# A change to a kernel

A Trainium2 kernel in raw Bass. Each change is traced through the code before it is run; then its result is given, and at the end why.

## The inputs

From the reference program:

~~~python
kernel_name = 'mk_macaron_d2_jaxref_r8_9b4be4'
~~~

The reference program's inputs, by name, type and shape:

~~~text
L0_attn_x: float32 [1, 2048, 128]
L0_attn_log_A: float32 [128, 64]
L0_attn_B_param: float32 [128, 64]
L0_attn_C_param: float32 [128, 64]
L0_attn_D_param: float32 [128]
L0_attn_log_dt: float32 [128]
L0_attn_ln_gamma: float32 [128]
L0_attn_ln_beta: float32 [128]
L0_attn_W_out: float32 [128, 128]
L0_attn_b_out: float32 [128]
L0_ffn_wqkv: float32 [2, 128, 1536]
L0_ffn_q_scale: float32 [2, 64]
L0_ffn_k_scale: float32 [2, 64]
L0_ffn_wo: float32 [2, 512, 128]
L0_ffn_ln_g: float32 [2, 128]
L0_ffn_ln_b: float32 [2, 128]
L0_ffn_w1: float32 [2, 128, 682]
L0_ffn_b1: float32 [2, 682]
L0_ffn_w2: float32 [2, 341, 128]
L0_ffn_b2: float32 [2, 128]
L1_attn_u_w: float32 [256, 128]
L1_attn_u_b: float32 [256]
L1_attn_v_w: float32 [256, 128]
L1_attn_v_b: float32 [256]
L1_attn_o_w: float32 [128, 256]
L1_attn_o_b: float32 [128]
L1_attn_t_zero: float32 [8, 1]
L1_attn_t_pos: float32 [8, 255]
L1_ffn_w_router: float32 [128, 8]
L1_ffn_w1: float32 [8, 128, 512]
L1_ffn_b1: float32 [8, 512]
L1_ffn_w2: float32 [8, 512, 128]
L1_ffn_b2: float32 [8, 128]
~~~

## The kernel

This version passes the check below. Parts that the changes do not touch are left out, as marked.

~~~python
from contextlib import ExitStack
import numpy as np
import concourse.bass as bass
from concourse import mybir
F32 = mybir.dt.float32
BF16 = mybir.dt.bfloat16
U32 = mybir.dt.uint32
ALU = mybir.AluOpType
ACT = mybir.ActivationFunctionType
AX = mybir.AxisListType
P = 128
T = 2048
DM = 128
C = 512
NCH = T // C
TILES = C // P
HEADS, DH, WIN = 8, 64, 64
HP = HEADS // 2
INNER = HEADS * DH
# ... lines 20 to 22 left out
L = 64
NL = T // L
NE, MH = 8, 512
MB = MH // P
# ... lines 27 to 32 left out
def shape_constants():
# ... lines 34 to 41 left out
    two = lambda a: np.concatenate([a, a], 1)
# ... lines 43 to 47 left out
    seen = np.where((k >= q) & (k <= q + WIN), 0.0, -1e30)
    tile = np.concatenate([np.roll(seen, WIN, 1), seen], 0)
    mask = np.tile(tile, (1, NCH * TILES))
    mask[:WIN, WIN:2 * WIN] = -1e30
    i = np.arange(P)
    ident = np.eye(P)
    centre = ident - 1.0 / DM
# ... lines 55 to 58 left out
    decays = taps + 1.0
    back = -(L - 1.0 - i[:, None] % L)
    expert = np.tile(np.arange(NE)[None, :], (P, 1))
    cols = [ident, centre, mean, heads, flip, taps, decays, expert, back,
            np.full((P, 1), LN_EPS), np.full((P, 1), 2.0 ** (SS_SHIFT - 84)),
            np.full((P, 1), 0.5 * SS_SHIFT * LN2), np.zeros((P, 1))]
    return rot, mask.astype(f), np.concatenate(cols, 1).astype(f)
NPRM_A, NPRM_M = 4, 9
WA_COLS = 3 * INNER + HP * DM + NPRM_A
WM_COLS = 2 * HID + 3 * DM + NPRM_M
# ... lines 69 to 75 left out
def macaron_kernel(nc, ins, out, stages="FSFMUM"):
    with ExitStack() as ctx:
# ... lines 78 to 88 left out
        X = cols(T)
# ... lines 90 to 92 left out
        WA, WM = cols(WA_COLS), cols(WM_COLS)
        CST = cols(5 * P + 2 * L + NE + 5)
        MASK = cols(T // 2).bitcast(BF16)
        IDENTB = cols(P // 2).bitcast(BF16)
        R = cols(2 * NE * MH)
        SSMP = cols(SSM_COLS + 2 * DM)
        work = top[0]
        ident, centre, mean, heads_sum, flip = [CST[:, k * P:(k + 1) * P] for k in range(5)]
        o = 5 * P
        taps, decays, expert_id = CST[:, o:o + L], CST[:, o + L:o + 2 * L], CST[:, o + 2 * L:o + 2 * L + NE]
        o += 2 * L + NE
        back, eps_c, tiny_c, unshift_c, zero_c = [CST[:, o + k:o + k + 1] for k in range(5)]
        w_qkv = WA[:, 0:3 * INNER]
        w_o = WA[:, 3 * INNER:3 * INNER + HP * DM].rearrange("p (h n) -> p h n", h=HP)
        prm_a = WA[:, WA_COLS - NPRM_A:WA_COLS]
# ... lines 108 to 119 left out
        rs, sq, lt, qf, pr, prt = [cols(2 * C).rearrange("p (b n) -> p b n", b=2) for _ in range(6)]
        KP = cols(2 * HP * (C + WIN)).rearrange("p (e h n) -> p e h n", e=2, h=HP)
        V = cols(TILES * HEADS * VW).rearrange("p (t h n) -> p t h n", t=TILES, h=HEADS)
        VS = cols(TILES * HEADS * VW).rearrange("p (t h n) -> p t h n", t=TILES, h=HEADS)
        ON = cols(TILES * INNER).rearrange("p (t n) -> p t n", t=TILES)
        OT = cols(HP * C).rearrange("p (h n) -> p h n", h=HP)
# ... lines 126 to 130 left out
        GL, HM = [cols(3 * C).rearrange("p (k n) -> p k n", k=3) for _ in range(2)]
        a_c, cb, edt, a_t, cb_t = log_a, prm_b, log_dt, log_a_t, prm_b_t
# ... lines 133 to 149 left out
        PB, WTS, OH, OH2, TOPV = [cols(T // P * NE).rearrange("p (t e) -> p t e", e=NE) for _ in range(5)]
# ... lines 151 to 156 left out
        TG = R.rearrange("p (d i) -> p d i", i=L)
# ... lines 158 to 160 left out
        kernel_dram = nc.dram_tensor("ssm_kernel", [P, 2 * L - 1], F32, kind="Internal")
        x_in, cst_in, rot_in, mask_in, ssm_in, kernel_out, toeplitz_in, e_in = [sem(n) for n in (
            "x_in", "cst_in", "rot_in", "mask_in", "ssm_in", "kernel_out", "toeplitz_in", "e_in")]
        wa_in, wm_in, hc_in, v_carry, v_shift, moe_w_in, moe_s_in, unit_in, x_out = [sem(n) for n in (
            "wa_in", "wm_in", "hc_in", "v_carry", "v_shift", "moe_w_in", "moe_s_in", "unit_in", "x_out")]
        table_dve, table_act, kt_prod, kt_weighed, kt_sum, kt_exp, kt_done, gt_prod, gt_exp, gt_done = [sem(n) for n in (
            "table_dve", "table_act", "kt_prod", "kt_weighed", "kt_sum", "kt_exp", "kt_done", "gt_prod", "gt_exp", "gt_done")]
        mask_done, pool_init, x_ffn, x_ssm, x_unit = [sem(n) for n in (
            "mask_done", "pool_init", "x_ffn", "x_ssm", "x_unit")]
# ... lines 170 to 181 left out
        proj, rotated, rot_sum, halo, no_keys, sq_done, ss_mm, ss_log, ss_rstd, unit_done = [sem(n) for n in (
            "proj", "rotated", "rot_sum", "halo", "no_keys", "sq_done", "ss_mm", "ss_log", "ss_rstd", "unit_done")]
        v_mm, v_evac, s_mm, s_max, s_sub, p_exp, pt_mm, pt_evac, o_mm, o_rec, o_norm = [sem(n) for n in (
            "v_mm", "v_evac", "s_mm", "s_max", "s_sub", "p_exp", "pt_mm", "pt_evac", "o_mm", "o_rec", "o_norm")]
        ot_mm, ot_evac, wo_mm = sem("ot_mm"), sem("ot_evac"), sem("wo_mm")
        ag_mm, gl_done, hm_done, w2_mm = sem("ag_mm"), sem("gl_done"), sem("hm_done"), sem("w2_mm")
        h_mm, h_gelu, o2_mm, o2_bias, o2_weighed, o2_acc, acc_mm, x_moe = [sem(n) for n in (
            "h_mm", "h_gelu", "o2_mm", "o2_bias", "o2_weighed", "o2_acc", "acc_mm", "x_moe")]
        def need(eng, s, n):
            eng.wait_ge(s, n + CREDIT)
        def give_credit(eng, mine):
            for s in mine:
                eng.sem_inc(s, CREDIT)
        plan, norms, seen = [], 0, {"F": 0, "S": 0, "M": 0, "U": 0}
        for kind in stages:
            plan.append((kind, norms, seen[kind]))
            norms += {"F": 3, "S": 2, "M": 1, "U": 1}[kind] * NCH
            seen[kind] += 1
        def x_whole(eng, k):
            if k == 0:
                eng.wait_ge(x_in, 16)
                return
            kind, _, run = plan[k - 1]
            if kind == "F":
                eng.wait_ge(x_ffn, run + 1)
            elif kind == "S":
                eng.wait_ge(x_ssm, NCH)
            elif kind == "M":
                need(eng, x_moe, NCH * (run + 1))
            else:
                eng.wait_ge(x_unit, NCH)
        def attention_steps(eng, call, d, step):
            count = 2 * NCH * call
            def run(steps, new, old):
                for t in steps:
                    def at(k):
                        chunk = new if t >= k else old
                        return chunk and ((t - k) % HEADS,) + chunk
                    step(t, at)
            run(range(HEADS), (0, d * NCH + count), None)
            with eng.Fori(0, NCH - 1) as i:
                run(range(HEADS), (i * C + C, d * NCH + i + (count + 1)), (i * C, d * NCH + i + count))
            run(range(DRAIN), None, ((NCH - 1) * C, d * NCH + (count + NCH - 1)))
        block = ctx.enter_context(nc.Block())
# ... lines 226 to 235 stand in the diff
                sp.dma_start(MW1, ins["mw1"]).then_inc(moe_w_in, 16)
                sp.dma_start(MW2, ins["mw2"]).then_inc(moe_w_in, 16)
            for k, (kind, norm0, run) in enumerate(plan):
                if kind == "F":
                    call = run
                    sp.wait_ge(pool_init, 3 * (call + 1))
                    need(sp, ln_out, norm0 + NCH)
                    def step(t, at):
                        if at(0):
                            u, c, g = at(0)
                            if u == 0:
                                need(sp, mlp_out, g + (1 - NCH))
                                need(sp, v_mm, g * TILES)
                                sp.dma_start(HC, YA[:, bass.ds(c, C)]).then_inc(hc_in, 16)
                            need(sp, copied, g * 8 + (u + 1))
                            for block in range(4):
                                to, frm = block * 32, (block ^ 1) * 32
                                sp.dma_start(SWAP[to:to + 32, u % 2], RAW[frm:frm + 32, u % 2]).then_inc(swap_in[u % 2], 16)
                    with sp.Fori(0, 2) as d:
                        attention_steps(sp, call, d, step)
                        need(sp, wo_mm, (d + (2 * call + 1)) * NCH)
                        sp.dma_start(WA, ins["wa"][bass.ds(d + 1, 1)].rearrange("o p n -> (o p) n")).then_inc(wa_in, 16)
                        need(sp, mlp_out, (d + (2 * call + 1)) * NCH)
                        sp.dma_start(WM, ins["wm"][bass.ds(d + 1, 1)].rearrange("o p n -> (o p) n")).then_inc(wm_in, 16)
                if kind == "S":
                    x_whole(sp, k)
                    sp.dma_start(E[0:L], ins["log_a_row"].partition_broadcast(L)).then_inc(e_in, 16)
                    sp.wait_ge(kt_done, 1)
                    sp.dma_start(kernel_dram.ap(), KC).then_inc(kernel_out, 16)
                    sp.wait_ge(kernel_out, 16)
                    sp.dma_start(TG[0:L], bass.AP(kernel_dram.ap().tensor, 0, [[1, L], [2 * L - 1, DM], [1, L]])).then_inc(toeplitz_in, 16)
                    if "M" in stages:
                        sp.wait_ge(x_ssm, NCH)
                        load_experts()
                if kind == "M":
                    if run == 0 and "S" not in stages:
                        load_experts()
                    x_whole(sp, k)
                    sp.dma_start(MB1, ins["mb1"]).then_inc(moe_s_in, 16)
                    sp.dma_start(MB2, ins["mb2"].partition_broadcast(P)).then_inc(moe_s_in, 16)
                    sp.dma_start(WR, ins["mwr"]).then_inc(moe_s_in, 16)
                if kind == "U":
                    x_whole(sp, k)
                    sp.dma_start(WU, ins["unit"]).then_inc(unit_in, 16)
            x_whole(sp, len(plan))
            sp.dma_start(out, X).then_inc(x_out, 16)
            sp.wait_ge(x_out, 16)
        @block.tensor
        def _(pe):
# ... lines 285 to 297 left out
            def attention(call, d):
# ... lines 299 to 317 left out
                def scores(h, c, g):
# ... lines 319 to 325 left out
                    mm(bk[:], IDENTB, MASK[:, bass.ds(c, C)], start=True, stop=False, skip_group_check=True)
# ... lines 327 to 334 left out
                def transpose_probs(h, c, g):
                    need(pe, p_exp, g * 8 + (h + 1))
                    need(pe, pt_evac, g * 8 + h)
                    for t in range(TILES):
                        last = nc.tensor.transpose(bank[5][:, t * P:(t + 1) * P], pr[:, h % 2, t * P:(t + 1) * P], ident)
# ... lines 340 to 351 left out
                def transpose_out(hp, g):
                    need(pe, o_norm, g * 8 + (2 * hp + 2))
                    if hp:
                        need(pe, ot_evac, g * HP + hp)
                    else:
                        need(pe, yb_ready, g)
                    for t in range(TILES):
                        last = nc.tensor.transpose(bank[7][:, t * P:(t + 1) * P], ON[:, t, hp * P:(hp + 1) * P], ident)
                    last.then_inc(ot_mm, 1)
                def output(g):
                    need(pe, ot_evac, g * HP + HP)
                    for hp in range(HP):
                        last = mm(bank[7][:], w_o[:, hp], OT[:, hp], start=(hp == 0), stop=(hp == HP - 1))
# ... lines 365 to 382 left out
                pe.wait_ge(wa_in, (d + (2 * call + 1)) * 16)
# ... lines 384 to 409 left out
            def ssm(norm0):
                need(pe, ln_out, norm0 + 2 * NCH)
                for q in range(8):
                    if q >= 4:
                        pe.wait_ge(u_evac, q - 3)
                    for k in range(4):
                        c = 4 * q + k
                        last = nc.tensor.transpose(bank[q % 4][0:L, k * P:(k + 1) * P], H2[:, c * L:(c + 1) * L], ident)
# ... lines 418 to 429 left out
                pe.wait_ge(gt_done, 4)
                for q in range(8):
# ... lines 432 to 435 left out
                    for k in range(16):
                        dd = 16 * q + k
                        last = mm(bank[q % 4][0:L, k * NL:(k + 1) * NL], TG[:, dd, :], UH[:, dd, :], start=True, stop=True)
# ... lines 439 to 447 left out
            def mixture(norm0, moe):
# ... lines 449 to 460 left out
                    need(pe, o2_bias, g * NE + (e - 1))
                    for t in range(TILES):
                        for j in range(MB):
                            last = mm(bank[4 + e % 2][:, t * P:(t + 1) * P], HB[:, e % 2, j, t * P:(t + 1) * P], MW2[:, e, j],
                                      start=(j == 0), stop=(j == MB - 1))
                    last.then_inc(o2_mm, 1)
                def transpose_sum(g):
                    need(pe, o2_acc, g * NE + NE)
                    need(pe, x_moe, g)
                    for t in range(TILES):
                        last = nc.tensor.transpose(bank[6][:, t * P:(t + 1) * P], ACC[:, t * P:(t + 1) * P], ident)
                    last.then_inc(acc_mm, 1)
                def chunk(c, g, before):
                    for e in range(NE):
                        hidden(e, c, g)
                        if e > 0:
                            if e == 1 and before is not None:
                                transpose_sum(before)
                            expert_out(e - 1, g)
                        elif before is not None:
                            expert_out(NE - 1, before)
                chunk(0, NCH * moe, None)
                with pe.Fori(0, NCH - 1) as i:
                    chunk(i * C + C, i + (NCH * moe + 1), i + NCH * moe)
                expert_out(NE - 1, NCH * moe + NCH - 1)
                transpose_sum(NCH * moe + NCH - 1)
            def unit(norm0):
                pe.wait_ge(unit_in, 16)
                for c in range(NCH):
                    pe.wait_ge(rms_sq, c + 1)
                    if c >= 2:
                        pe.wait_ge(rms_sqrt, c - 1)
                    mm(bank[6 + c % 2][:], mean, sq[:, c % 2], start=True, stop=True).then_inc(rms_mm, 1)
                for c in range(NCH):
                    pe.wait_ge(xn_done, c + 1)
                    for k in range(4):
                        if c:
                            pe.wait_ge(uv_silu, 4 * (c - 1) + k + 1)
                        mm(bank[k][:], WU[:, k * P:(k + 1) * P], H2[:, c * C:(c + 1) * C], start=True, stop=True).then_inc(uv_mm, 1)
                    pe.wait_ge(gated, 2 * c + 2)
                    if c >= 2:
                        pe.wait_ge(unit_sum, c - 1)
                    for k in range(2):
# ... lines 504 to 515 stand in the diff
                        norm(YB, n1, lambda c: need(pe, yb_ready, d * NCH + c + (2 * NCH * run + 1)))
                        mlp(run, d, n1)
                elif kind == "S":
                    norm(YB, norm0 + NCH, lambda c: need(pe, ln_out, c + (norm0 + 1)))
                    ssm(norm0)
                elif kind == "M":
                    mixture(norm0, run)
                elif kind == "U":
                    unit(norm0)
        @block.scalar
        def _(act):
            A = nc.scalar.activation
            give_credit(act, [v_carry, ln_sq, ln_log, ln_rstd, copied, sq_done, ss_log, ss_rstd, v_evac, p_exp, pt_evac,
                              ot_evac, gl_done, h_gelu])
            def log_exp_table():
                act.add_instruction(mybir.InstLoadActFuncSet(
                    act_func_set_id=LOG_EXP_SET, name=nc.get_next_instruction_name(),
                    engine=mybir.EngineType.Activation))
            def norm(n0):
                for c in range(NCH + 1):
                    if c < NCH:
                        need(act, ln_cen, n0 + (c + 1))
                        need(act, ln_var, n0 + (c - 1))
                        A(sq[:, c % 2], bank[c][:], ACT.Square).then_inc(ln_sq, 1)
                    if c:
                        need(act, ln_var, n0 + c)
                        need(act, ln_rstd, n0 + (c - 2))
                        A(lt[:, (c - 1) % 2], bank[3 + c][:], ACT.Ln, bias=eps_c).then_inc(ln_log, 1)
                        need(act, ln_log, n0 + c)
                        need(act, ln_out, n0 + (c - 2))
                        A(rs[:, (c - 1) % 2], lt[:, (c - 1) % 2], ACT.Exp, scale=-0.5, bias=zero_c).then_inc(ln_rstd, 1)
            def attention(call, d):
                def square(u, c, g):
                    need(act, proj, g * 8 + (u + 1))
                    need(act, rotated, g * 8 + (u - 1))
                    A(sq[:, 0], bank[u % 2][:], ACT.Square).then_inc(sq_done, 1)
                    A(RAW[:, u % 2], bank[u % 2][:], ACT.Copy).then_inc(copied, 1)
                def evacuate_v(c, g):
                    need(act, o_mm, g * 8)
                    A(VS[WIN:P, 0], V[WIN:P, TILES - 1], ACT.Copy).then_inc(v_carry, 1)
                    for t in range(TILES):
                        need(act, v_mm, g * TILES + (t + 1))
                        if t == TILES - 1:
                            need(act, v_carry, 2 * g + 1)
                        A(V[:, t, :, 0:DH], bank[3 + (t + PROJECT_V - SCORES) % 2][:].rearrange("p (h n) -> p h n", h=HEADS),
                          ACT.Copy).then_inc(v_evac, 1)
                    need(act, v_evac, g * TILES + TILES - 1)
                    A(VS[WIN:P, 1:TILES], V[WIN:P, 0:TILES - 1], ACT.Copy).then_inc(v_carry, 1)
                def inverse_norm(u, c, g):
                    need(act, ss_mm, g * 8 + (u + 1))
                    A(lt[:, 0], bank[2][:], ACT.Ln, scale=2.0 ** SS_SHIFT, bias=tiny_c).then_inc(ss_log, 1)
                    need(act, ss_log, g * 8 + (u + 1))
                    need(act, unit_done, g * 8 + (u - 1))
                    A(rs[:, u % 2], lt[:, 0], ACT.Exp, scale=-0.5, bias=unshift_c).then_inc(ss_rstd, 1)
                def exp(h, c, g):
                    need(act, s_sub, g * 8 + (h + 1))
                    A(pr[:, h % 2], pr[:, h % 2], ACT.Exp, bias=zero_c).then_inc(p_exp, 1)
                def evacuate_probs(h, c, g):
                    need(act, pt_mm, g * 8 + (h + 1))
                    A(prt[:, h % 2], bank[5][:], ACT.Copy).then_inc(pt_evac, 1)
                def evacuate_out(hp, g):
                    need(act, ot_mm, g * HP + (hp + 1))
                    A(OT[:, hp], bank[7][:], ACT.Copy).then_inc(ot_evac, 1)
                def step(t, at):
                    if at(0):
                        square(*at(0))
                    if at(PROBS):
                        exp(*at(PROBS))
                    if t == PROJECT_V and at(0):
                        evacuate_v(*at(0)[1:])
                    if at(0):
                        inverse_norm(*at(0))
                    if at(PAIR_OUT) and at(PAIR_OUT)[0] % 2 == 0:
                        evacuate_out(at(PAIR_OUT)[0] // 2, at(PAIR_OUT)[2])
                    if at(PROBS):
                        evacuate_probs(*at(PROBS))
                attention_steps(act, call, d, step)
            def mlp(call, d):
                with act.Fori(0, NCH) as i:
                    g = d * NCH + i + 2 * NCH * call
                    for j, (k0, m) in enumerate(HBLK):
                        need(act, ag_mm, g * 3 + (j + 1))
                        A(GL[0:m, j], bank[2 * j + 1][0:m, :], ACT.Gelu, bias=prm_m[0:m, 5 + j:6 + j]).then_inc(gl_done, 1)
            def small_tables():
                act.wait_ge(ssm_in, 16)
                A(a_c, log_a, ACT.Exp, bias=zero_c).then_inc(table_act, 1)
# ... lines 602 to 615 stand in the diff
                q4 = DM * NS // 4
                for q in range(4):
                    v = E[0:L, q * q4:(q + 1) * q4]
                    A(v, v, ACT.Exp, bias=zero_c[0:L]).then_inc(e_exp, 1)
                for q in range(4):
                    v = E[0:L, q * q4:(q + 1) * q4]
                    act.wait_ge(e_prod, q + 1)
                    A(v, v, ACT.Exp, scale=back[0:L], bias=zero_c[0:L]).then_inc(e_done, 1)
                for q in range(8):
                    act.wait_ge(u_mm, q + 1)
                    A(UH[0:L, :, 4 * q:4 * q + 4], bank[q % 4][0:L, :].rearrange("p (c d) -> p d c", d=DM),
                      ACT.Copy).then_inc(u_evac, 1)
                tables()
                act.wait_ge(state_mm, 8)
                for q in range(8):
                    act.wait_ge(y_mm, q + 1)
                    A(YS[0:L, :, 16 * q:16 * q + 16], bank[q % 4][0:L, :].rearrange("p (d c) -> p c d", c=NL),
                      ACT.Copy).then_inc(y_evac, 1)
                for q in range(NCH):
                    act.wait_ge(yt_mm, q + 1)
                    A(YT[:, q * C:(q + 1) * C], bank[4 + q][:], ACT.Copy).then_inc(yt_evac, 1)
            def mixture(moe):
                act.wait_ge(moe_s_in, 48 * (moe + 1))
                act.wait_ge(router_dve, ROUTER_STEPS * moe + 2)
                A(PB, PB, ACT.Exp, bias=zero_c).then_inc(router_exp, 1)
                with act.Fori(0, NCH) as i:
                    g = i + NCH * moe
                    for e in range(NE):
                        need(act, o2_mm, g * NE + (e - 1))
                        for j in range(MB):
                            need(act, h_mm, g * (NE * MB) + (e * MB + j + 1))
                            A(HB[:, e % 2, j], bank[j][:], ACT.Gelu_apprx_tanh,
                              bias=MB1[:, e * MB + j:e * MB + j + 1]).then_inc(h_gelu, 1)
            def unit(norm0):
                act.wait_ge(unit_in, 16)
                need(act, ln_out, norm0 + NCH)
                for c in range(NCH):
                    if c >= 2:
                        act.wait_ge(rms_mm, c - 1)
                    A(sq[:, c % 2], YB[:, c * C:(c + 1) * C], ACT.Square).then_inc(rms_sq, 1)
                for c in range(NCH):
                    act.wait_ge(rms_mm, c + 1)
                    A(H2[:, c * C:(c + 1) * C], bank[6 + c % 2][:], ACT.Sqrt, bias=zero_c).then_inc(rms_sqrt, 1)
                for c in range(NCH):
                    if c:
                        act.wait_ge(uo_mm, c)
                    for k in range(4):
                        act.wait_ge(uv_mm, 4 * c + k + 1)
# ... lines 664 to 672 stand in the diff
                        norm(d * NCH + (norm0 + NCH))
                        mlp(run, d)
                        log_exp_table()
                elif kind == "S":
                    norm(norm0 + NCH)
                    ssm(norm0)
                elif kind == "M":
                    mixture(run)
                    log_exp_table()
                elif kind == "U":
                    unit(norm0)
                    log_exp_table()
        @block.vector
        def _(dve):
            TT = nc.vector.tensor_tensor
            STT = nc.vector.scalar_tensor_tensor
            give_credit(dve, [v_shift, ln_mid, ln_out, mlp_out, yb_ready, rotated, unit_done, s_max, s_sub, o_rec, o_norm,
                              hm_done, o2_bias, o2_weighed, o2_acc, x_moe])
            halves = ((0, DH, 0), (DH, P, 1))
            def wide(v, n):
                return v.unsqueeze(2).to_broadcast([v.shape[0], v.shape[1], n])
            def across(v, n):
                return v.unsqueeze(1).to_broadcast([v.shape[0], n, v.shape[1]])
            def small_tables():
                dve.wait_ge(ssm_in, 16)
                TT(cb, prm_c, prm_b, ALU.mult).then_inc(table_dve, 1)
                TT(cb_t[L:P], prm_c_t[L:P], prm_b_t[L:P], ALU.mult).then_inc(table_dve, 1)
                dve.wait_ge(table_dve, 2)
                dve.wait_ge(table_act, 4)
                nc.vector.tensor_scalar(a_c, a_c, edt, -1.0, ALU.mult, ALU.mult).then_inc(table_dve, 1)
                nc.vector.tensor_scalar(cb, cb, edt, None, ALU.mult).then_inc(table_dve, 1)
                STT(out=a_t[L:P], in0=a_t[L:P], scalar=-1.0, in1=edt_row[L:P], op0=ALU.mult, op1=ALU.mult).then_inc(table_dve, 1)
                TT(cb_t[L:P], cb_t[L:P], edt_row[L:P], ALU.mult).then_inc(table_dve, 1)
            def tables():
                nc.vector.memset(KC[:, L:2 * L - 1], 0.0)
                taps_at = lambda b: slice(KTN * b, KTN * b + KTN)
                for b in range(L // KTN + 1):
                    if b < L // KTN:
                        if b >= 2:
                            dve.wait_ge(kt_sum, b - 1)
                        TT(KT[:, b % 2], wide(taps[:, taps_at(b)], NS), across(a_c, KTN), ALU.mult).then_inc(kt_prod, 1)
                    if b:
                        v = KT[:, (b - 1) % 2]
                        dve.wait_ge(kt_exp, b)
                        TT(v, v, across(cb, KTN), ALU.mult).then_inc(kt_weighed, 1)
                        dve.wait_ge(kt_weighed, b)
# ... lines 719 to 732 stand in the diff
                    write(c, n0 + c)
            def plain(c, n):
                TT(YB[:, c * C:(c + 1) * C], bank[c][:], rs[:, c % 2], ALU.mult).then_inc(ln_out, 1)
            def shifted(c, n):
                for p0, p1, shift in halves:
                    last = TT(YA[p0:p1, c * C + shift:(c + 1) * C + shift], bank[c][p0:p1, :], rs[p0:p1, c % 2], ALU.mult)
                last.then_inc(ln_out, 1)
            def affine(gain, bias):
                def write(c, n):
                    buf = (ta, tb)[c % 2]
                    if c >= 2:
                        need(dve, ln_out, n - 1)
                    TT(buf, bank[c][:], rs[:, c % 2], ALU.mult).then_inc(ln_mid, 1)
                    need(dve, ln_mid, n_mid[0] + n)
                    nc.vector.tensor_scalar(H2[:, c * C:(c + 1) * C], buf, gain, bias, ALU.mult, ALU.add).then_inc(ln_out, 1)
                return write
            def attention(call, d):
                def rotate(u, c, g):
                    k = u % 2
                    chunk = bass.ds(c, C)
                    dve.wait_ge(swap_in[k], (g * HP + (u // 2 + 1)) * 64)
                    STT(out=tb, in0=SWAP[:, k], scalar=prm_a[:, 2 * k + 1:2 * k + 2], in1=ROT[:, 2 * k + 1, chunk],
                        op0=ALU.mult, op1=ALU.mult)
                    need(dve, unit_done, g * 8 + u)
                    STT(out=ta, in0=RAW[:, k], scalar=prm_a[:, 2 * k:2 * k + 1], in1=ROT[:, 2 * k, chunk],
                        op0=ALU.mult, op1=ALU.mult).then_inc(rotated, 1)
                def normalise(u, c, g):
                    hp = u // 2
                    need(dve, ss_rstd, g * 8 + (u + 1))
                    need(dve, rot_sum, g * 8 + (u + 1))
                    if u % 2 == 0:
                        last = STT(out=qf[:, hp % 2], in0=rs[:, 0], scalar=1e12, in1=ta, op0=ALU.min, op1=ALU.mult)
                    else:
                        need(dve, halo, g * HP + (hp + 1))
                        for e in range(2):
                            p0, p1 = e * DH, (e + 1) * DH
                            last = STT(out=KP[p0:p1, e, hp, WIN:WIN + C], in0=rs[p0:p1, 1], scalar=1e12,
                                       in1=ta[p0:p1], op0=ALU.min, op1=ALU.mult)
                    last.then_inc(unit_done, 1)
                def softmax(h, c, g):
                    by_row = lambda a: a.rearrange("p (t k) -> p t k", t=TILES)
                    need(dve, s_mm, g * 8 + (h + 1))
                    nc.vector.tensor_reduce(mx[:, h % 2], by_row(bank[3 + h % 2][:]), AX.X, ALU.max).then_inc(s_max, 1)
                    need(dve, s_max, g * 8 + (h + 1))
                    TT(by_row(pr[:, h % 2]), by_row(bank[3 + h % 2][:]), wide(mx[:, h % 2], P), ALU.subtract).then_inc(s_sub, 1)
                def divide(h, c, g):
                    o = bank[6][:, 0:TILES * VW].rearrange("p (t n) -> p t n", n=VW)
                    need(dve, o_mm, g * 8 + (h + 1))
                    nc.vector.reciprocal(rec[:, h % 2].unsqueeze(2), o[:, :, DH:VW]).then_inc(o_rec, 1)
                    need(dve, o_rec, g * 8 + (h + 1))
                    TT(ON[:, :, h * DH:(h + 1) * DH], o[:, :, 0:DH], wide(rec[:, h % 2], DH), ALU.mult).then_inc(o_norm, 1)
                def residual(c, g):
                    need(dve, wo_mm, g + 1)
                    for p0, p1, shift in halves:
                        to = bass.ds(c + shift, C)
                        last = TT(YB[p0:p1, to], bank[7][p0:p1, :], YA[p0:p1, to], ALU.add)
                    last.then_inc(yb_ready, 1)
                def step(t, at):
# ... lines 791 to 798 left out
                    if t == PROJECT_V and at(0):
                        g = at(0)[2]
                        need(dve, v_evac, g * TILES + TILES)
                        nc.vector.tensor_scalar(VS[0:WIN], V[0:WIN], 1.0, None, ALU.mult).then_inc(v_shift, 1)
                    if t == OUTPUT - HEADS and at(HEADS):
                        residual(*at(HEADS)[1:])
                dve.wait_ge(wa_in, (d + (2 * call + 1)) * 16)
                attention_steps(dve, call, d, step)
            def mlp(call, d):
                def gate(c, g):
                    for j, (k0, m) in enumerate(HBLK):
                        need(dve, gl_done, g * 3 + (j + 1))
                        need(dve, w2_mm, g * 3 + (j - 2))
                        STT(out=HM[0:m, j], in0=bank[2 * j][0:m, :], scalar=prm_m[0:m, 2 + j:3 + j], in1=GL[0:m, j],
                            op0=ALU.add, op1=ALU.mult).then_inc(hm_done, 1)
# ... lines 814 to 827 left out
            def ssm(norm0):
                need(dve, ln_out, norm0 + 2 * NCH)
                dve.wait_ge(table_act, 5)
                nc.vector.tensor_copy(A64[L:P], wide(a64_row[L:P], NL)).then_inc(ssm_sum, 1)
# ... lines 832 to 834 left out
                for q in range(4):
                    dve.wait_ge(e_exp, q + 1)
                    v = E[0:L, q * (DM * NS // 4):(q + 1) * (DM * NS // 4)].rearrange("p (d n) -> p d n", n=NS)
                    TT(v, v, wide(edt_row[0:L, 32 * q:32 * q + 32], NS), ALU.mult).then_inc(e_prod, 1)
                tables()
                for q in range(8):
# ... lines 841 to 843 left out
                    if q % 4 == 3:
# ... lines 845 to 847 left out
                        nc.vector.tensor_tensor_scan(flat(UH), flat(A64), flat(SS), 0.0, ALU.mult, ALU.add).then_inc(state_scan, 1)
                for q in range(NCH):
# ... lines 850 to 853 left out
                    TT(X[:, c], X[:, c], SSO[:, c], ALU.add).then_inc(x_ssm, 1)
            def mixture(moe):
# ... lines 856 to 862 left out
                chained(nc.vector.tensor_reduce(RM, rt, AX.X, ALU.max))
                chained(TT(PB, rt, wide(RM, NE), ALU.subtract))
                dve.wait_ge(router_exp, moe + 1)
                chained(nc.vector.tensor_reduce(RSUM, PB, AX.X, ALU.add))
                chained(nc.vector.reciprocal(RSUM, RSUM))
                chained(TT(PB, PB, wide(RSUM, NE), ALU.mult))
# ... lines 869 to 874 left out
                chained(nc.vector.tensor_copy(IDXF, TOPI))
                for k, oh in enumerate((WTS, OH)):
                    chained(TT(oh, across(expert_id, T // P), IDXF[:, :, k:k + 1].to_broadcast([P, T // P, NE]), ALU.is_equal))
                    chained(TT(oh, oh, TOPV[:, :, k:k + 1].to_broadcast([P, T // P, NE]), ALU.mult))
                chained(TT(WTS, WTS, OH, ALU.add))
                assert n[0] == ROUTER_STEPS * (moe + 1)
                with dve.Fori(0, NCH) as i:
                    g = i + NCH * moe
                    tiles = lambda a: a.rearrange("p (t n) -> p t n", t=TILES)
                    for e in range(NE):
                        tmp = TMP[:, e % 2]
                        need(dve, o2_mm, g * NE + (e + 1))
                        TT(tiles(tmp), tiles(bank[4 + e % 2][:]), across(MB2[:, e * DM:(e + 1) * DM], TILES), ALU.add).then_inc(o2_bias, 1)
                        need(dve, o2_bias, g * NE + (e + 1))
                        w = WTS[:, bass.ds(i * TILES, TILES), e:e + 1].to_broadcast([P, TILES, DM])
                        if e == 0:
                            need(dve, acc_mm, g)
                        TT(tiles(tmp if e else ACC), tiles(tmp), w, ALU.mult).then_inc(o2_weighed if e else o2_acc, 1)
                        if e:
                            need(dve, o2_weighed, g * (NE - 1) + e)
                            TT(ACC, ACC, tmp, ALU.add).then_inc(o2_acc, 1)
                        need(dve, o2_acc, g * NE + (e + 1))
                    need(dve, acc_mm, g + 1)
                    c = bass.ds(i * C, C)
                    STT(out=X[:, c], in0=bank[6][:], scalar=0.5, in1=X[:, c], op0=ALU.mult, op1=ALU.add).then_inc(x_moe, 1)
            def unit():
                for c in range(NCH):
                    r = H2[:, c * C:(c + 1) * C]
                    dve.wait_ge(rms_sqrt, c + 1)
                    nc.vector.tensor_scalar(r, r, 1e-8, None, ALU.add).then_inc(rms_dve, 1)
                    dve.wait_ge(rms_dve, 2 * c + 1)
                    nc.vector.reciprocal(r, r).then_inc(rms_dve, 1)
                    dve.wait_ge(rms_dve, 2 * c + 2)
                    TT(r, YB[:, c * C:(c + 1) * C], r, ALU.mult).then_inc(xn_done, 1)
                for c in range(NCH):
                    cc = slice(c * C, (c + 1) * C)
                    dve.wait_ge(uv_silu, 4 * c + 4)
                    for k in range(2):
                        STT(out=UV[:, k], in0=UV[:, k], scalar=WU[:, 6 * P + 4 + k:6 * P + 5 + k], in1=UV[:, 2 + k],
                            op0=ALU.mult, op1=ALU.mult).then_inc(gated, 1)
                    dve.wait_ge(uo_mm, c + 1)
                    STT(out=lt[:, c % 2], in0=bank[4 + c % 2][:], scalar=WU[:, 6 * P + 6:6 * P + 7], in1=YB[:, cc],
                        op0=ALU.add, op1=ALU.add).then_inc(unit_sum, 1)
# ... lines 918 to 933 stand in the diff
                    with dve.Fori(0, 2) as d:
                        attention(run, d)
                        dve.wait_ge(wm_in, (d + (2 * run + 1)) * 16)
                        norm_chunks(d * NCH + (norm0 + NCH), affine(prm_m[:, 0:1], prm_m[:, 1:2]))
                        mlp(run, d)
                    affines += 2 * NCH
                    need(dve, mlp_out, 2 * NCH * (run + 1))
                    for p0, p1, shift in halves:
                        last = STT(out=X[p0:p1, :], in0=YA[p0:p1, shift:shift + T], scalar=0.5, in1=X[p0:p1, :],
                                   op0=ALU.mult, op1=ALU.add)
                    last.then_inc(x_ffn, 1)
                elif kind == "S":
                    n_mid = [affines + 1 - (norm0 + NCH)]
                    norm_chunks(norm0 + NCH, affine(ln_gamma, ln_beta))
                    affines += NCH
                    ssm(norm0)
                elif kind == "M":
                    mixture(run)
                elif kind == "U":
                    unit()
        @block.gpsimd
        def _(pool):
# ... lines 956 to 961 stand in the diff
                    x_whole(pool, k)
                nc.gpsimd.memset(KP, 0.0).then_inc(pool_init, 1)
                nc.gpsimd.memset(V, 0.0).then_inc(pool_init, 1)
                pool.wait_ge(pool_init, 3 * run + 2)
                nc.gpsimd.memset(V[:, :, :, DH:VW], 1.0).then_inc(pool_init, 1)
                with pool.Fori(0, 2) as d:
                    need(pool, s_mm, (d + 2 * run) * (NCH * 8))
                    zeros = zero_c.unsqueeze(2).to_broadcast([P, HP, WIN])
                    for e in range(2):
                        last = nc.gpsimd.tensor_tensor(KP[:, e, :, C:C + WIN], zeros, zeros, ALU.add)
                    last.then_inc(no_keys, 1)
                    with pool.Fori(0, NCH) as i:
                        g = d * NCH + i + 2 * NCH * run
                        pool.wait_ge(no_keys, d + (2 * run + 1))
                        for u in range(2 * HP):
                            need(pool, rotated, g * 8 + (u + 1))
                            nc.gpsimd.tensor_tensor(ta, ta, tb, ALU.add).then_inc(rot_sum, 1)
                            if u % 2:
                                nc.gpsimd.tensor_copy(KP[:, :, u // 2, 0:WIN], KP[:, :, u // 2, C:C + WIN]).then_inc(halo, 1)
def kernel(**inputs):
    from concourse.bacc import Bacc
    from concourse.bass_utils import run_bass_kernel_spmd
    a = {k: np.asarray(v) for k, v in inputs.items()}
    rot, mask, cst = shape_constants()
    col = lambda v: v.reshape(-1, 1)
    half = DH // 2
    wa, wm = [], []
    for l in range(2):
        wqkv, qs, ks = a["L0_ffn_wqkv"][l], a["L0_ffn_q_scale"][l], a["L0_ffn_k_scale"][l]
        turn = lambda s: np.concatenate([s[half:], s[:half]])
        twice = lambda s: col(np.concatenate([s, s]))
        wo = a["L0_ffn_wo"][l].reshape(HP, P, DM).transpose(1, 0, 2).reshape(P, HP * DM)
        wa.append(np.concatenate([wqkv, wo,
                                  twice(qs), twice(turn(qs)), twice(ks), twice(turn(ks))], 1))
        w2 = np.zeros((3 * P, DM), np.float32)
        w2[:HID] = a["L0_ffn_w2"][l]
        b1 = np.zeros((2, 3 * P), np.float32)
        b1[:, :HID] = a["L0_ffn_b1"][l].reshape(2, HID)
        wm.append(np.concatenate([a["L0_ffn_w1"][l], w2.reshape(3, P, DM).transpose(1, 0, 2).reshape(P, 3 * DM),
                                  col(a["L0_ffn_ln_g"][l]), col(a["L0_ffn_ln_b"][l]), b1.reshape(6, P).T,
                                  col(a["L0_ffn_b2"][l])], 1))
    def by_state(v):
        return np.concatenate([v.T, v.T], 0)
# ... lines 1005 to 1014 left out
    arrays = {
        "x": a["L0_attn_x"][0].T, "rot": rot, "mask": mask, "cst": cst, "wa": np.stack(wa + wa[:1]), "wm": np.stack(wm + wm[:1]),
# ... lines 1017 to 1024 left out
    ins = {k[3:]: nc.dram_tensor(k, v.shape, F32, kind="ExternalInput").ap() for k, v in arrays.items()}
    out = nc.dram_tensor("out_0", (DM, T), F32, kind="ExternalOutput").ap()
    macaron_kernel(nc, ins, out)
    r = run_bass_kernel_spmd(nc, [arrays], core_ids=[0])
    return np.ascontiguousarray(r.results[0]["out_0"].T).reshape(1, T, DM)
~~~

## The check

Each version is built for the chip and then run in the instruction-level simulator with its race detector on. The run must end, and the outputs must be finite and agree with the reference within bounds. A version can fail by a data race, a semaphore race, a deadlock, NaN or inf, wrong values, a read of memory that it has not written, or a refusal by the build. The simulator fills memory that was never written with NaN and refuses most reads of bytes that still belong to an earlier tile.

## Change 1, to the kernel above

~~~diff
--- before.py
+++ after.py
@@ -226,10 +226,10 @@
         @block.sync
         def _(sp):
             sp.dma_start(CST, ins["cst"]).then_inc(cst_in, 16)
+            sp.dma_start(X, ins["x"]).then_inc(x_in, 16)
+            sp.dma_start(WA, ins["wa"][0]).then_inc(wa_in, 16)
+            sp.dma_start(ON.rearrange("p t n -> p (t n)"), ins["mask"]).then_inc(mask_in, 16)
             sp.dma_start(SSMP[:, 0:SSM_COLS], ins["ssm"]).then_inc(ssm_in, 16)
-            sp.dma_start(X, ins["x"]).then_inc(x_in, 16)
-            sp.dma_start(ON.rearrange("p t n -> p (t n)"), ins["mask"]).then_inc(mask_in, 16)
-            sp.dma_start(WA, ins["wa"][0]).then_inc(wa_in, 16)
             sp.dma_start(ROT, ins["rot"]).then_inc(rot_in, 16)
             sp.dma_start(WM, ins["wm"][0]).then_inc(wm_in, 16)
             def load_experts():
@@ -504,12 +504,12 @@
                         last = mm(bank[4 + c % 2][:], WU[:, 4 * P + k * P:4 * P + (k + 1) * P], UV[:, k], start=(k == 0), stop=(k == 1))
                     last.then_inc(uo_mm, 1)
             pe.wait_ge(cst_in, 16)
-            pe.wait_ge(mask_done, 1)
             for k, (kind, norm0, run) in enumerate(plan):
                 x_whole(pe, k)
                 norm(X, norm0, lambda c: None)
                 if kind == "F":
                     need(pe, ln_out, norm0 + NCH)
+                    pe.wait_ge(mask_done, 1)
                     with pe.Fori(0, 2) as d:
                         attention(run, d)
                         n1 = d * NCH + (norm0 + NCH)
@@ -602,14 +602,15 @@
                 A(edt, log_dt, ACT.Exp, bias=zero_c).then_inc(table_act, 1)
                 A(a_t[L:P], log_a_t[L:P], ACT.Exp, bias=zero_c[L:P]).then_inc(table_act, 1)
                 A(edt_row, log_dt_row, ACT.Exp, bias=zero_c).then_inc(table_act, 1)
+            def decays_exp():
+                for q in range(4):
+                    act.wait_ge(gt_prod, q + 1)
+                    v = TG[L:P, 32 * q:32 * q + 32, :]
+                    A(v, v, ACT.Exp, bias=zero_c[L:P]).then_inc(gt_exp, 1)
             def tables():
                 for b in range(L // KTN):
                     act.wait_ge(kt_prod, b + 1)
                     A(KT[:, b % 2], KT[:, b % 2], ACT.Exp, bias=zero_c).then_inc(kt_exp, 1)
-                for q in range(4):
-                    act.wait_ge(gt_prod, q + 1)
-                    v = TG[L:P, 32 * q:32 * q + 32, :]
-                    A(v, v, ACT.Exp, bias=zero_c[L:P]).then_inc(gt_exp, 1)
             def ssm(norm0):
                 A(a64_row[L:P], a_t[L:P], ACT.Exp, scale=float(L), bias=zero_c[L:P]).then_inc(table_act, 1)
                 act.wait_ge(e_in, 16)
@@ -664,9 +665,14 @@
                         A(UV[:, k], bank[k][:], ACT.Silu, bias=WU[:, 6 * P + k:6 * P + k + 1]).then_inc(uv_silu, 1)
             act.wait_ge(cst_in, 16)
             log_exp_table()
-            small_tables()
             for k, (kind, norm0, run) in enumerate(plan):
+                if kind == "S" and k:
+                    decays_exp()
                 norm(norm0)
+                if k == 0:
+                    small_tables()
+                if kind == "S" and k == 0:
+                    decays_exp()
                 if kind == "F":
                     with act.Fori(0, 2) as d:
                         attention(run, d)
@@ -719,14 +725,6 @@
                         nc.vector.tensor_reduce(KC[:, taps_at(b - 1)], v, AX.X, ALU.add).then_inc(kt_sum, 1)
                 dve.wait_ge(kt_sum, L // KTN)
                 TT(KC[:, L - 1:L], KC[:, L - 1:L], prm_d, ALU.add).then_inc(kt_done, 1)
-                for q in range(5):
-                    if q < 4:
-                        TT(TG[L:P, 32 * q:32 * q + 32, :], wide(a_t[L:P, 32 * q:32 * q + 32], L), across(decays[L:P], 32),
-                           ALU.mult).then_inc(gt_prod, 1)
-                    if q:
-                        dve.wait_ge(gt_exp, q)
-                        v = TG[L:P, 32 * q - 32:32 * q, :]
-                        TT(v, v, wide(cb_t[L:P, 32 * q - 32:32 * q], L), ALU.mult).then_inc(gt_done, 1)
             def norm_chunks(n0, write):
                 for c in range(NCH):
                     need(dve, ln_rstd, n0 + (c + 1))
@@ -918,16 +916,17 @@
                     dve.wait_ge(unit_sum, c + 1)
                     TT(X[:, cc], X[:, cc], lt[:, c % 2], ALU.add).then_inc(x_unit, 1)
             dve.wait_ge(cst_in, 16)
-            dve.wait_ge(mask_in, 16)
-            nc.vector.tensor_copy(MASK, ON.rearrange("p t n -> p (t n)"))
-            nc.vector.tensor_copy(IDENTB, ident).then_inc(mask_done, 1)
-            small_tables()
-            dve.wait_ge(rot_in, 16)
             affines = 0
             for k, (kind, norm0, run) in enumerate(plan):
                 if kind == "F":
                     nc.vector.memset(YA[DH:P, 0:1], 0.0)
                 norm_chunks(norm0, shifted if kind == "F" else plain)
+                if k == 0:
+                    dve.wait_ge(mask_in, 16)
+                    nc.vector.tensor_copy(MASK, ON.rearrange("p t n -> p (t n)"))
+                    nc.vector.tensor_copy(IDENTB, ident).then_inc(mask_done, 1)
+                    small_tables()
+                    dve.wait_ge(rot_in, 16)
                 if kind == "F":
                     n_mid = [affines + 1 - (norm0 + NCH)]
                     nc.vector.memset(YB[DH:P, 0:1], 0.0)
@@ -956,6 +955,19 @@
             give_credit(pool, [rot_sum, halo])
             pool.wait_ge(cst_in, 16)
             for k, (kind, norm0, run) in enumerate(plan):
+                run_f = sum(before == "F" for before, _, _ in plan[:k])
+                if kind == "S":
+                    if run_f:
+                        need(pool, halo, HP * 2 * NCH * run_f)
+                    pool.wait_ge(table_dve, 6)
+                    wide = lambda v: v.unsqueeze(2).to_broadcast([L, 32, L])
+                    for q in range(4):
+                        nc.gpsimd.tensor_tensor(TG[L:P, 32 * q:32 * q + 32, :], wide(a_t[L:P, 32 * q:32 * q + 32]),
+                                                decays[L:P].unsqueeze(1).to_broadcast([L, 32, L]), ALU.mult).then_inc(gt_prod, 1)
+                    for q in range(4):
+                        pool.wait_ge(gt_exp, q + 1)
+                        v = TG[L:P, 32 * q:32 * q + 32, :]
+                        nc.gpsimd.tensor_tensor(v, v, wide(cb_t[L:P, 32 * q:32 * q + 32]), ALU.mult).then_inc(gt_done, 1)
                 if kind != "F":
                     continue
                 if k:
~~~

### Trace

1. Hunks in the diff's order.
 - SP: initial loads reordered to CST, X, WA, mask into `ON`, SSMP, ROT, WM.
 - PE: `wait_ge(mask_done, 1)` moves from before the plan loop to after norm(X) inside kind F.
 - ACT: the TG exponentials leave `tables()` and become `decays_exp()`.
 - ACT main: `small_tables()` moves behind the first `norm`; `decays_exp()` precedes the norm of a later S stage.
 - DVE `tables()`: loses both TG multiplies, gt_prod, gt_done and the waits on gt_exp.
 - DVE main: mask copy, small tables and the rot_in wait move behind the first `norm_chunks`.
 - Pool: at S, both multiplies into `TG[L:P]`, with waits on halo, table_dve and gt_exp.

2. The plan for "FSFMUM" is F(norm0 0), S(12), F(20), M, U, M. Only k=1 is S, so `decays_exp()` runs once, through `kind == "S" and k`. The other branch needs k==0 and stays idle. gt_prod, gt_exp and gt_done each reach exactly 4, with one producer each.

3. Initial loads. Each has its own semaphore. X is waited by `x_whole(pe, 0)` at x_in 16, SSMP by both `small_tables` at ssm_in 16, and WA by `pe.wait_ge(wa_in, 16)` at d=0, call=0. The HWDGE does not complete in FIFO order, but no consumer infers one load from another. The reorder changes no destination.

4. Can `ON`, holding the mask, be overwritten before the now later copy? The first norm writes `sq`, `lt`, `rs` on ACT and `YA` through `shifted` on DVE. `sq`, `lt`, `rs` and `ON` are separate `cols(...)` allocations. The first printed engine write of ON is `divide` on DVE, behind the copy in DVE program order and behind o_mm, which needs attention scores. Pool's memsets hit KP and V, also separate allocations.

5. Can PE read MASK or IDENTB too soon? The printed reader is `mm(bk[:], IDENTB, MASK[...])` in `scores`, inside `attention`, and `pe.wait_ge(mask_done, 1)` stands before that Fori. The printed ACT and DVE norm code reads neither; PE's `norm` body is left out, but its printed argument is X. At run 1 the wait is already satisfied.

6. Startup cycle? PE norm(0) needs x_in and norm partners. ACT norm(0) waits on ln_cen, ln_var and ln_out; DVE `norm_chunks(0, shifted)` waits on ln_rstd. None of these waits on mask_done or table semaphores. After that ACT waits only ssm_in and adds 4 to table_act; DVE waits mask_in, ssm_in, table_dve 2 and table_act 4, then rot_in. PE waits ln_out 4 and mask_done 1. Every edge points backwards, so startup proceeds. `rot_in` is still waited before `rotate` reads ROT.

7. Table counts. DVE increments table_dve twice, waits 2, then four more times: 6. Pool's `wait_ge(table_dve, 6)` therefore covers `a_t` (fifth) and `cb_t` (sixth). The fifth table_act increment, `a64_row` in ACT `ssm`, comes after `decays_exp()`, whose gt_prod wait depends on table_dve 6. So it is ordered after DVE's wait for table_act 4. That chain also orders ACT's read of a_t after the DVE write.

8. Pool operands. `a_t[L:P, 32q:32q+32]` is [64,32], widened to [64,32,64]; `decays[L:P]` is [64,64], unsqueezed to [64,1,64] and broadcast to [64,32,64]; the output TG slice is [64,32,64]. q=0 covers d 0..31, q=2 covers 64..95, q=3 covers 96..127, all of DM. All operands are fp32 SBUF on partitions 64..127, so Pool needs no PSUM. CST was waited by `pool.wait_ge(cst_in, 16)`. `wide` is defined locally, and `run_f` counts 1 at k=1.

9. Pool halo wait: each chunk increments halo for four odd u, and 8 chunks give 32. `HP * 2 * NCH * run_f` = 4*2*4*1 = 32, with CREDIT added by `need` and given by Pool. Exactly reachable.

10. Pool to ACT to Pool on one quarter. Pool writes quarter q and increments gt_prod to q+1; ACT waits q+1, does the Exp, increments gt_exp; Pool waits q+1 and multiplies in place. The Trainium skill's GPSIMD page warns that consecutive Pool instructions do not synchronise the Q7 cores. Here the second product is behind a semaphore chain from the first, and operands stay on their own partitions. Running all four first products ahead is harmless, since quarters are disjoint.

11. Deadlock around S? ACT finishes F0, then waits gt_prod 1..4. Pool needs F0's attention and table_dve 6, both already produced without ACT's S work. gt_exp comes from ACT at once. Then ACT enters norm(12), releasing DVE and PE. The old order needed DVE between; no cycle replaces it.

12. Does early TG writing hit live bytes? Pool may now write R while F0's MLP still runs. TG needs 128*64 = 8192 columns, all of `R = cols(2 * NE * MH)`. R is allocated before `work = top[0]`. `load_experts()` is called after `x_ssm`, before SP enters F1, so the expert weights sit loaded through F1. If MW1 and MW2 are the two halves of R, as its size 2*NE*MH suggests, F buffers cannot share it. Their definitions, and those of KT and KC, are left out and are not guessed at. TG[0:L] is loaded by DMA on other partitions.

13. Removed DVE waits. `gt_exp` on DVE also followed ACT's KT exps; those remain covered by `kt_exp` per block and `kt_sum`. On ACT, the gt_prod wait stood between KT use and the YS writes. Now ACT waits `state_mm` 8 and `y_mm`; the y matmuls read TG[:,dd,:] including rows filled by the toeplitz DMA, which SP issues only after kt_done and kernel_out. The PE wait on toeplitz_in falls in left-out lines, which the diff does not alter.

14. PE's `gt_done, 4` precedes the y matmuls and is now met by Pool's four second products, each after its own gt_exp. Later R reuse by `load_experts` waits x_ssm 4, downstream of those matmuls.

15. Activation tables. `small_tables` uses Exp after norm(0), with the log/exp set loaded at the start. `decays_exp()` follows F0's Fori, whose last body line is `log_exp_table()` after the Gelu of `mlp`. The right set is active.

16. SBUF ports: Pool and DVE may contend during F0's MLP; the Trainium skill's SBUF page describes an exclusive lock that blocks the loser, which costs time, not values. The arithmetic is the same pair of fp32 products.

17. Weighing: no printed line gives a fault. The riskiest new access is Pool's early write of `TG[L:P]`, closed for operands by `pool.wait_ge(table_dve, 6)` and for readers by `pe.wait_ge(gt_done, 4)`; the residue is an unseen alias of R. The forecast is a pass.

Verdict before the run: it passes the check (chance of passing: 86 in 100).

### Result

The version passed the check.

## Why change 1 passed

A near version failed with a data race:

~~~text
RaceCondition: Serialization hazard (Pool instruction with Q7 core 4 reading SBUF partitions 64-79 then Pool instruction with Q7 core 0 reading SBUF partitions 64-79): the earlier instruction is Pool instruction #109 and engine Pool is only synchronized with Pool instructions through #107 when the current instruction issues; two Q7 cores both reading, or both writing, the same 16 SBUF partitions at the same time can corrupt data and hang the Pool engine (seen on trn2 hardware). Make the Pool engine wait for the earlier instruction's completion before it issues the current one.
Earlier instruction:
[cut]
~~~

From that version to this one:

~~~diff
--- before.py
+++ after.py
@@ -956,5 +956,8 @@
             pool.wait_ge(cst_in, 16)
             for k, (kind, norm0, run) in enumerate(plan):
+                run_f = sum(before == "F" for before, _, _ in plan[:k])
                 if kind == "S":
+                    if run_f:
+                        need(pool, halo, HP * 2 * NCH * run_f)
                     pool.wait_ge(table_dve, 6)
                     wide = lambda v: v.unsqueeze(2).to_broadcast([L, 32, L])
~~~

The weak place is Pool's step from F0 into S. In F, Pool's last instructions, the `ta` add and `nc.gpsimd.tensor_copy(KP[:, :, u // 2, 0:WIN], ...)`, start at partition 0, so Q7 core 4 serves partitions 64-79. The moved products work on `TG[L:P]`, `a_t[L:P]` and `decays[L:P]`, which start at 64, so core 0 serves 64-79.

The message gives the deciding rule: two cores reading, or both writing, the same 16 partitions at once is a hazard, whatever the bytes. The skill's GPSIMD page adds that one Pool instruction does not hold back the next.

The near version differs only in the missing `need(pool, halo, HP * 2 * NCH * run_f)`. Its `pool.wait_ge(table_dve, 6)` is fed by start-up work and says nothing of F0's last Pool instruction. The message names core 4, then core 0; the pair is likely the last halo copy (#109) and the first `TG` product.

At S, `run_f` is 1 and the wait is 4*2*4*1 = 32, the last copy's increment. Each core takes instructions in order, so that copy's completion also covers the add before it. On leaving S, `x_whole(pool, k)` waits for x_ssm, downstream of `gt_done`, before the KP memset. Before the change DVE did these products.

On a chip. No chip run of this version is shown, and a pass in the simulator leaves that open.

The trace in hindsight. The forecast was right. Step 9 came to the deciding line and proved the halo wait reachable: four increments in each of 8 chunks give 32. It treated the wait only as a possible hang and never said what it protects. Step 10 raised unsynchronised Q7 cores, but only between the two products inside S, and missed the change of start partition from 0 to 64 after F0. Step 17 therefore named other lines as the closing ones. Steps 5, 12 and 13 touched left-out lines; step 12 also guessed that MW1 and MW2 are the halves of R. The pass shows no conflict there in the simulator.

To carry over. When work moves onto Pool with operands that start at another partition than the Pool instructions before it, check for a wait on the completion of the last earlier one, even if the buffers are disjoint; check the way back as well.
